# A change to a kernel

A Trainium2 kernel in raw Bass. Each change is traced through the code before it is run; then its result is given, and at the end why.

## The inputs

The reference program's inputs, by name, type and shape:

~~~text
L0_attn_x: float32 [4, 512, 256]
L0_attn_pre_norm_w: float32 [256]
L0_attn_w_a: float32 [256, 256]
L0_attn_w_i: float32 [256, 256]
L0_attn_w_v: float32 [256, 256]
L0_attn_out_proj_w: float32 [256, 256]
L0_attn_decay_bias: float32 [256]
L0_attn_ffn_norm_w: float32 [256]
L0_attn_w_gate_up: float32 [256, 2048]
L0_attn_w_down: float32 [1024, 256]
L0_ffn_w_router: float32 [256, 8]
L0_ffn_w_fc: float32 [8, 256, 256]
L0_ffn_w_proj: float32 [8, 256, 256]
~~~

## The kernel

This version passes the check below. Parts that the changes do not touch are left out, as marked.

~~~python
import concourse.bass as bass
from concourse import mybir
from contextlib import ExitStack
ALU = mybir.AluOpType
ACT = mybir.ActivationFunctionType
F32 = mybir.dt.float32
F32R = mybir.dt.float32r
F16 = mybir.dt.float16
BF16 = mybir.dt.bfloat16
I32 = mybir.dt.int32
U32 = mybir.dt.uint32
AX = mybir.AxisListType
P = 128
SCAN = 64
LN_EPS = 1e-5
RMS_EPS = 1e-6
DECAY_MIN = 1e-10
GAIN_MIN = 1e-4
LOW = -3.0e38
KB = 1024
class Chain:
    def __init__(self, eng, sem):
        self.eng, self.sem, self.n = eng, sem, 0
    def step(self, ins):
        ins.then_inc(self.sem, 1)
        self.n += 1
        self.eng.wait_ge(self.sem, self.n)
def recurrent_moe_block(nc, x, pre_norm_w, w_a, w_i, w_v, out_proj_w, decay_bias, ffn_norm_w,
                        w_gate_up, w_down, w_router, w_fc, w_proj, out):
    B, S, D = x.shape
    E = w_router.shape[1]
    FF = w_down.shape[0]
    K = D // P
    J = S // P
    T = B * J
    M = FF // P
    TOP = 2
    XG = 4
    YB = 4
    N = T * P
    ROW = D + E
    NB = (TOP * T * P - E) // P + E
# ... lines 43 to 45 left out
    xh_dram = nc.dram_tensor("xh_dram", [N + P, ROW], F32, kind="Internal").ap()
    xh_t = xh_dram[0:N, 0:D].rearrange("(b j p) d -> b p j d", p=P, j=J)
    acc_dram = [nc.dram_tensor(f"acc{u}_dram", [N + P, D], F32, kind="Internal").ap() for u in range(2)]
    acc_t = [a[0:N].rearrange("(b j p) d -> b p j d", p=P, j=J) for a in acc_dram]
    with ExitStack() as ctx:
        def sem(name):
            return ctx.enter_context(nc.semaphore(name))
        ROOM = 212000
        arena = ctx.enter_context(nc.sbuf_tensor("arena", [P, ROOM // 4], F32))
        ORIGIN = nc.sbuf_base - ROOM
        top = [0]
        def room(size):
            at = top[0]
            top[0] = (at + size + 31) // 32 * 32
            assert top[0] <= ROOM, top[0]
            return at
        SIZE = {F32: 4, F32R: 4, F16: 2, BF16: 2, I32: 4, U32: 4}
        def put(name, shape, dt=F32, at=None):
            size = SIZE[dt]
            for n in shape[1:]:
                size *= n
            at = room(size) if at is None else at
            return nc.alloc_sbuf_tensor_at(name, shape, dt, offset=ORIGIN + at)
        pre_w, ffn_w, bias = put("pre_w", [P, K]), put("ffn_w", [P, K]), put("bias", [P, K])
        ident, ones = put("ident", [P, P]), put("ones", [P, P])
        before, ones_bf = put("before", [P, P], BF16), put("ones_bf", [P, P], BF16)
# ... lines 72 to 80 left out
        stats, mv = put("stats", [P, T, 6]), put("mv", [P, T, 2])
        tv, rn1, nb1, negm = put("tv", [P, T]), put("rn1", [P, T]), put("nb1", [P, T]), put("negm", [P, T])
        q, q2, qt = put("q", [P, T]), put("q2", [P, T]), put("qt", [P, T])
        prob = put("prob", [P, TOP, T])
# ... lines 85 to 90 left out
        def halves(name, shape, hi, lo):
            return put(name + "_hi", shape, F32R, hi), put(name + "_lo", shape, F32R, lo), put(name + "_raw", shape, F32, lo)
        Wgu = halves("Wgu", [P, K, 2 * FF], room(16 * KB), room(16 * KB))
        Wd = halves("Wd", [P, M, D], room(8 * KB), room(8 * KB))
        Wfc_hi_at, Wfc_lo_at = room(16 * KB), room(16 * KB)
        Wfc = halves("Wfc", [P, E, K, D], Wfc_hi_at, Wfc_lo_at)
        Wpj_hi_at, Wpj_lo_at = room(16 * KB), room(16 * KB)
        Wpj = halves("Wpj", [P, E, K, D], Wpj_hi_at, Wpj_lo_at)
        Waiv_at = Wpj_lo_at
        Waiv = halves("Waiv", [P, K, 3 * D], Waiv_at, Waiv_at + 6 * KB)
        Wo = put("Wo", [P, K, D])
        hT = [(put(f"hT{u}_hi", [P, K, S], F32R, at), put(f"hT{u}_lo", [P, K, S], F32R, at + 4 * KB))
              for u, at in enumerate((Wpj_hi_at, Wpj_hi_at + 8 * KB))]
        slot_at = [room(8 * KB) for _ in range(3)]
        dec = [put(f"dec{b}", [P, K, S], F32, slot_at[b % 3]) for b in range(B)]
        gi = [put(f"gi{b}", [P, K, S], F32, slot_at[b % 3] + 4 * KB) for b in range(B)]
        cum_at = room(4 * KB)
        cum = put("cum", [P, K, S], F32, cum_at)
        X = [put(f"X{b}", [P, J, D]) for b in range(B)]
        h2T_at = [room(8 * KB), slot_at[1]]
        h2T = [(put(f"h2T{u}_hi", [P, K, S], F32R, at), put(f"h2T{u}_lo", [P, K, S], F32R, at + 4 * KB))
               for u, at in enumerate(h2T_at)]
        gu_at = room(4 * KB)
        gu = [put(f"gu{u}", [P, S], F32, gu_at + 2 * KB * u) for u in range(2)]
        guT_at = room(8 * KB)
        gain = [put(f"gain{b}", [P, K, S], F32, at)
                for b, at in enumerate((cum_at, Wpj_hi_at, Wpj_hi_at + 4 * KB, cum_at))]
        guT = [(put(f"guT{u}_hi", [P, S], F32R, guT_at + 4 * KB * u),
                put(f"guT{u}_lo", [P, S], F32R, guT_at + 4 * KB * u + 2 * KB)) for u in range(2)]
        xhT = [put(f"xhT{u}", [P, K, S], F32, guT_at + 4 * KB * u) for u in range(2)]
        moe_at = room(20 * KB - 256)
        at_lane = put("at_lane", [P, TOP * T, P], F16, moe_at)
        zero = put("zero", [P, ROW], F32, moe_at)
        id_block = put("id_block", [P, TOP * T, NB + 1], F16, moe_at + 8 * KB)
        h2_first = put("h2_first", [P, J, D], F32, moe_at + 8 * KB + 2560)
        junk_first = put("junk_first", [P, J, D], BF16, moe_at + 8 * KB + 2560)
        over = [moe_at + 12 * KB + 2560]
        def small(name, shape, dt=F32):
            size = SIZE[dt]
            for n in shape[1:]:
                size *= n
            at = over[0]
            over[0] = (at + size + 31) // 32 * 32
            return put(name, shape, dt, at)
        logit, lg2, tmp = small("logit", [P, T, E]), small("lg2", [P, T, E]), small("tmp", [P, T, E])
        best, first = small("best", [P, TOP, T]), small("first", [P, TOP, T])
# ... lines 137 to 146 left out
        hi_f, lo_f = small("hi_f", [P, TOP * T]), small("lo_f", [P, TOP * T])
        assert over[0] <= moe_at + 20 * KB - 256
        over = [Wpj_lo_at + 12 * KB]
        at_block = small("at_block", [P, TOP * T, NB + 1], F16)
        past, expert_f = small("past", [P, NB + 1, E]), small("expert_f", [P, NB + 1])
        assert over[0] <= Wpj_lo_at + 16 * KB
        over = [moe_at]
        xg = [small(f"xg{u}", [P, ROW]) for u in range(XG)]
        xgT = [(small(f"xgT{u}_hi", [P, K, P], F32R), small(f"xgT{u}_lo", [P, K, P], F32R)) for u in range(2)]
        act_e = [small(f"act_e{u}", [P, D]) for u in range(2)]
        aT = [(small(f"aT{u}_hi", [P, K, P], F32R), small(f"aT{u}_lo", [P, K, P], F32R)) for u in range(2)]
        yb = [small(f"yb{u}", [P, D]) for u in range(YB)]
        assert over[0] <= moe_at + 20 * KB - 256
        h2 = [h2_first] + [put("h2", [P, J, D], F32, cum_at)] * (B - 1)
        junk = [junk_first] + [put("junk", [P, J, D], BF16, cum_at)] * (B - 1)
        ps = ctx.enter_context(nc.psum_tensor("ps", [P, 8, 512], F32))
        x_loaded = [sem(f"x_loaded{b}") for b in range(B)]
        small_loaded, router_loaded, wo_loaded = sem("small_loaded"), sem("router_loaded"), sem("wo_loaded")
        consts_ready = sem("consts_ready")
        w_hi, w_lo, we_lo = sem("w_hi"), sem("w_lo"), sem("we_lo")
        dve_chain, pool_chain = sem("dve_chain"), sem("pool_chain")
        var_ready, rstd_ready, xh_ready = sem("var_ready"), sem("rstd_ready"), sem("xh_ready")
        xh_stored = [sem(f"xh_stored{b}") for b in range(B)]
        xT_done, hT_hi, hT_split, xhT_copied = sem("xT_done"), sem("hT_hi"), sem("hT_split"), sem("xhT_copied")
        logit_done, logit_copied = sem("logit_done"), sem("logit_copied")
        q2_ready, q_ready = sem("q2_ready"), sem("q_ready")
        zero_row, zero_stored = sem("zero_row"), sem("zero_stored")
        x_copied = sem("x_copied")
        aiv_done, a_ready, ig_ready, iv_ready = sem("aiv_done"), sem("a_ready"), sem("ig_ready"), sem("iv_ready")
        square_ready, sqrt_ready, signal_ready, rec_ready = (sem("square_ready"), sem("sqrt_ready"),
                                                             sem("signal_ready"), sem("rec_ready"))
# ... lines 178 to 194 left out
        def rows(w):
            return w.rearrange("(k p) n -> p k n", p=P)
# ... lines 197 to 205 left out
        FFN_FIRST, FFN_ALL = 6, len(pieces)
# ... lines 207 to 210 left out
        ALL = len(pieces)
        UNDER_SCAN, UNDER_ROUTING = ALL - 4, ALL - 1
        w_loaded = [sem(f"w_loaded{n}") for n in range(ALL)]
        TX, LOGIT = 0, 7
        T1, T2, FC, PJ = 2, 3, 6, 7
        DOWN = 4
        def rec_bank(b, n):
            return 2 + (6 * b + n) % 5
        def rec_taken(b, n):
            return (a_ready, ig_ready, iv_ready)[n // 2], K * b + n % 2 + 1
        FIRST = 4
        LAST = 19
        PROJECT = {5: 1, 9: 2, 15: 3}
        TURN = {6: 1, 12: 2, 18: 3}
        def first_block(d):
            return sum((3 if e == LAST else 2) + (e in PROJECT) + (e in TURN) for e in range(FIRST, d))
        def blocks_of(d):
            return range(first_block(d), first_block(d) + (3 if d == LAST else 2))
        def block_after(d):
            return first_block(d) + 2
        assert blocks_of(LAST)[-1] == NB - 1
        def added(i):
            return y_added[i % 2], 16 * (i // 2 + 1)
        def gu_bank(d):
            if d < FIRST:
                return 2 * ((d + 1) % 2)
            return 0 if d <= LAST else 2 * ((d - LAST) % 2)
        def gu_bank_before(d):
            for e in range(d - 1, -1, -1):
                if gu_bank(e) == gu_bank(d):
                    return e
            return None
        PRODUCTS = ((0, 0), (0, 1), (1, 0))
        block = ctx.enter_context(nc.Block())
        @block.sync
        def _(sp):
            def load_x(b):
                sp.dma_start(X[b][:, :, :], x_t[b]).then_inc(x_loaded[b], 16)
            def load_piece(n):
                sp.dma_start(pieces[n][1][2], pieces[n][0]).then_inc(w_loaded[n], 16)
# ... lines 251 to 267 left out
            sp.dma_start(acc_dram[0][0:N], x.rearrange("b s d -> (b s) d")).then_inc(x_copied, 16)
            sp.wait_ge(aiv_done, 6 * B)
            for n in range(UNDER_SCAN, UNDER_ROUTING):
                load_piece(n)
# ... lines 272 to 286 left out
        def _(pe):
            def product(dst, lhs, rhs, start, stop, group=False):
                return nc.tensor.matmul(dst, lhs, rhs, start=start, stop=stop, skip_group_check=group)
            def keep_clock(n, bank):
                for _ in range(n):
                    nc.tensor.matmul(ps[:, bank, 0:P], ones_bf[:, :], before[:, :], start=True, stop=True)
            def transpose_tokens(src, bank, done):
                for k in range(K):
                    for j in range(J):
                        last = nc.tensor.transpose(ps[:, bank + k, j * P:(j + 1) * P],
                                                   src[:, j, k * P:(k + 1) * P], ident[:, :])
                last.then_inc(done, 1)
            def transpose_x(c):
                pe.wait_ge(xh_ready, c + 1)
                if c:
                    pe.wait_ge(xhT_copied, c)
                transpose_tokens(X[c], TX, xT_done)
            def logits(c):
                pe.wait_ge(xhT_copied, c + 1)
                if c == 0:
                    pe.wait_ge(router_loaded, 16)
                for j in range(J):
                    t = J * c + j
                    for k in range(K):
                        last = nc.tensor.matmul(ps[:, LOGIT, t * E:(t + 1) * E], xhT[c % 2][:, k, j * P:(j + 1) * P],
                                                Wr[:, k, :], start=k == 0, stop=k == K - 1)
                last.then_inc(logit_done, 1)
            def aiv(b, n):
                what, r = n // 2, n % 2
                if n == 0:
                    pe.wait_ge(hT_split, K * (b + 1))
                    if b == 0:
                        pe.wait_ge(w_lo, 3)
                p = 6 * b + n - 5
                if p >= 0:
                    pe.wait_ge(*rec_taken(p // 6, p % 6))
                col = what * D + r * P
                for m, (l, h) in enumerate(PRODUCTS):
                    for k in range(K):
                        last = product(ps[:, rec_bank(b, n), :], Waiv[l][:, k, col:col + P], hT[b % 2][h][:, k, :],
                                       m + k == 0, m == 2 and k == K - 1)
                last.then_inc(aiv_done, 1)
            def output_projection(b, side):
                if side == 0:
                    pe.wait_ge(rec_ready, K * (b + 1))
                    if b == 0:
                        pe.wait_ge(wo_loaded, 16)
                        pe.wait_ge(xhT_copied, B)
                    else:
                        pe.wait_ge(*[(gu_ready, d + 1) for d in PROJECT if PROJECT[d] == b][0])
                for j in (2 * side, 2 * side + 1):
                    for k in range(K):
                        last = nc.tensor.matmul(ps[:, side, (j % 2) * D:(j % 2 + 1) * D],
                                                dec[b][:, k, j * P:(j + 1) * P], Wo[:, k, :], start=k == 0, stop=k == K - 1)
                last.then_inc(o_done, 1)
            def transpose_h2(b, k):
                if k == 0:
                    pe.wait_ge(h2_ready, b + 1)
                    if b == 0:
                        pe.wait_ge(x1_done, J)
                    else:
                        pe.wait_ge(*[(gu_ready, d + 1) for d in TURN if TURN[d] == b][0])
                for j in range(J):
                    last = nc.tensor.transpose(ps[:, k, j * P:(j + 1) * P], h2[b][:, j, k * P:(k + 1) * P], ident[:, :])
                last.then_inc(h2T_done, 1)
            def count():
                pe.wait_ge(both_ready, 1)
                bothv = both[:, :, :].rearrange("p e t -> p (e t)")
                nc.tensor.matmul(ps[:, 7, 0:E * T], before[:, :], bothv, start=True, stop=True)
                nc.tensor.matmul(ps[:, 7, E * T:2 * E * T], ones_bf[:, :], bothv, start=True, stop=True).then_inc(count_done, 1)
            def slots():
                pe.wait_ge(a_ready, K * B)
                for k in range(TOP):
                    pe.wait_ge(block_ready, k + 1)
                    pe.wait_ge(lane_ready, 2 * k + 2)
                    for n in range(k * T, (k + 1) * T):
                        last = nc.tensor.matmul(ps[:, 6, 0:NB + 1], at_lane[:, n, :], id_block[:, n, :],
                                                start=n == 0, stop=n == TOP * T - 1)
                last.then_inc(slots_done, 1)
# ... lines 366 to 396 left out
            def down(d, js=range(J)):
# ... lines 398 to 404 left out
                for j in js:
                    for n, (l, h) in enumerate(PRODUCTS):
                        last = product(ps[:, DOWN + j // 2, (j % 2) * D:(j % 2 + 1) * D],
                                       guT[d % 2][l][:, j * P:(j + 1) * P], Wd[h][:, m, :],
                                       m == 0 and j % 2 == 0 and n == 0, m == M - 1 and n == 2, True)
                if js[-1] == J - 1:
                    last.then_inc(down_done, 1)
            pe.wait_ge(consts_ready, 1)
            keep_clock(56, 7)
            transpose_x(0)
            keep_clock(24, 7)
            for n in range(4):
                aiv(0, n)
            transpose_x(1)
            aiv(0, 4)
            aiv(0, 5)
            logits(0)
            aiv(1, 0)
            aiv(1, 1)
            transpose_x(2)
            for n in range(2, 4):
                aiv(1, n)
            logits(1)
            for n in range(4, 6):
                aiv(1, n)
            transpose_x(3)
            logits(2)
            output_projection(0, 0)
            output_projection(0, 1)
            logits(3)
            for n in range(4):
                aiv(2, n)
            count()
            transpose_h2(0, 0)
            transpose_h2(0, 1)
            aiv(2, 4)
            aiv(2, 5)
            for n in range(6):
                aiv(3, n)
            for d in range(FIRST):
                gate_up(d, 0)
                gate_up(d, 1)
                if d == 2:
                    slots()
                if d:
                    down(d - 1)
# ... lines 451 to 453 left out
            def load_experts(i):
                n = min(XG, NB - i)
                regs = sets[i // XG % 2][:n]
                pe.reg_load(regs, expert_u[0:1, i:i + n])
                for v, reg in enumerate(regs):
                    expert[i + v] = pe.snap(reg, min_val=0, max_val=E - 1)
            def block_transpose(bank, src, done):
                for k in range(K):
                    last = nc.tensor.transpose(ps[:, bank, k * P:(k + 1) * P], src[:, k * P:(k + 1) * P], ident[:, :])
                last.then_inc(done, 1)
            def layer(bank, lhs, w, v, done):
                for n, (l, h) in enumerate(PRODUCTS):
                    for k in range(K):
                        last = product(ps[:, bank, 0:D], lhs[l][:, k, :], w[h][:, v, k, :],
                                       n + k == 0, n == 2 and k == K - 1)
                last.then_inc(done, 1)
# ... lines 470 to 542 left out
        def _(act):
            A = nc.scalar
            def weights_hi(n):
                if n == UNDER_SCAN:
                    act.wait_ge(aiv_done, 6 * B)
                    act.wait_ge(signal_ready, K * 3)
                act.wait_ge(w_loaded[n], 16)
                A.activation(pieces[n][1][0], pieces[n][1][2], ACT.Copy).then_inc(w_hi, 1)
            def normalise_x(c):
                act.wait_ge(rstd_ready, c + 1)
                for j in range(J):
                    t = J * c + j
                    last = A.activation(X[c][:, j, :], X[c][:, j, :], ACT.Identity, scale=rn1[:, t:t + 1],
                                        bias=nb1[:, t:t + 1])
                last.then_inc(xh_ready, 1)
            def store_xh(c):
                act.wait_ge(xh_ready, c + 1)
                act.dma_start(xh_t[c], X[c][:, :, :]).then_inc(xh_stored[c], 16)
            def split_h(c):
                act.wait_ge(xT_done, c + 1)
                if c == 0:
                    act.wait_ge(small_loaded, 48)
                if c >= 2:
                    act.wait_ge(aiv_done, 6 * (c - 1))
                for k in range(K):
                    A.activation(hT[c % 2][0][:, k, :], ps[:, TX + k, :], ACT.Copy,
                                 scale=pre_w[:, k:k + 1]).then_inc(hT_hi, 1)
            def copy_xh(c):
                act.wait_ge(hT_split, K * (c + 1))
                if c >= 2:
                    act.wait_ge(logit_done, c - 1)
                A.activation(xhT[c % 2][:, :, :], ps[:, TX:TX + 2, :], ACT.Copy).then_inc(xhT_copied, 1)
            def decay(b, r):
                act.wait_ge(aiv_done, 6 * b + r + 1)
                if b == 3:
                    act.wait_ge(o_done, 2)
                A.activation(dec[b][:, r, :], ps[:, rec_bank(b, r), :], ACT.Sigmoid, bias=bias[:, r:r + 1]).then_inc(a_ready, 1)
            def input_gate(b, r):
                act.wait_ge(aiv_done, 6 * b + 3 + r)
                A.activation(gi[b][:, r, :], ps[:, rec_bank(b, 2 + r), :], ACT.Sigmoid).then_inc(ig_ready, 1)
            def decay_squares(b):
                for r in range(K):
                    act.wait_ge(a_ready, K * b + r + 1)
                    if b in (1, 2):
                        act.wait_ge(aiv_done, 6 * 3)
                    if b == 3:
                        act.wait_ge(rec_ready, r + 1)
                    A.activation(gain[b][:, r, :], dec[b][:, r, :], ACT.Square).then_inc(square_ready, 1)
            def gains(b):
                for r in range(K):
                    act.wait_ge(square_ready, K * b + r + 1)
                    A.activation(gain[b][:, r, :], gain[b][:, r, :], ACT.Sqrt, scale=-1.0,
                                 bias=one[:, 0:1]).then_inc(sqrt_ready, 1)
            def squares(b):
                for j in range(J):
                    act.wait_ge(x1_done, J * b + j + 1)
                    last = A.activation(junk[b][:, j, :], X[b][:, j, :], ACT.Square, accum_out=ssq[:, J * b + j:J * b + j + 1])
                last.then_inc(ssq_ready, 1)
            def normalise(b):
                act.wait_ge(rn2_ready, b + 1)
                for j in range(J):
                    last = A.activation(h2[b][:, j, :], X[b][:, j, :], ACT.Copy, scale=rn2[:, J * b + j:J * b + j + 1])
                last.then_inc(h2_ready, 1)
            def split_h2(b):
                if b >= 2:
                    act.wait_ge(u_done, M * (b - 1))
                for k in range(K):
                    act.wait_ge(h2T_done, K * b + k + 1)
                    A.activation(h2T[b % 2][0][:, k, :], ps[:, k, :], ACT.Copy,
                                 scale=ffn_w[:, k:k + 1]).then_inc(h2T_hi, 1)
            def probabilities():
                act.wait_ge(gap_ready, 1)
                for k, sign in enumerate((1.0, -1.0)):
                    A.activation(prob[:, k, :], gap[:, :], ACT.Sigmoid, scale=sign).then_inc(prob_ready, 1)
            def gate(d):
                act.wait_ge(g_done, d + 1)
                if d >= 2:
                    act.wait_ge(gu_split, d - 1)
                A.activation(gu[d % 2][:, :], ps[:, gu_bank(d), :], ACT.Sigmoid if d < 2 else ACT.Silu).then_inc(sg_ready, 1)
            def split_gu(d):
                act.wait_ge(gu_ready, d + 1)
                if d >= 2:
                    act.wait_ge(down_done, d - 1)
                if d < 2:
                    act.wait_ge(logit_done, B)
                A.activation(guT[d % 2][0][:, :], gu[d % 2][:, :], ACT.Copy).then_inc(gu_hi, 1)
            flat = "p k n -> p (k n)"
            def block_in(i):
                act.wait_ge(t1_done, i + 1)
                if i >= 2:
                    act.wait_ge(fc_done, i - 1)
                A.activation(xgT[i % 2][0][:, :, :].rearrange(flat), ps[:, T1, 0:D], ACT.Copy).then_inc(xg_hi, 1)
            def block_y(i):
                act.wait_ge(pj_done, i + 1)
                act.wait_ge(p_ready, i + 1)
                if i >= YB:
                    act.wait_ge(*added(i - YB))
                A.activation(yb[i % YB][:, :], ps[:, PJ, 0:D], ACT.Copy,
                             scale=p_slot[:, i % 4:i % 4 + 1]).then_inc(y_ready, 1)
            def block_middle(i):
                act.wait_ge(t2_done, i + 1)
                if i >= 2:
                    act.wait_ge(pj_done, i - 1)
                A.activation(aT[i % 2][0][:, :, :].rearrange(flat), ps[:, T2, 0:D], ACT.Copy).then_inc(a_hi, 1)
            def block_relu(i):
                act.wait_ge(fc_done, i + 1)
                if i >= 2:
                    act.wait_ge(t2_done, i - 1)
                A.activation(act_e[i % 2][:, :], ps[:, FC, 0:D], ACT.Relu).then_inc(relu_done, 1)
            act.wait_ge(consts_ready, 1)
            for dst, src in ((pre_w, pre_norm_w), (ffn_w, ffn_norm_w), (bias, decay_bias)):
                act.dma_start(dst[:, :], src.rearrange("(k p) -> p k", p=P),
                              allow_slow_non_contiguous=True).then_inc(small_loaded, 16)
            for n in range(3):
                weights_hi(n)
            normalise_x(0)
            store_xh(0)
            normalise_x(1)
            split_h(0)
            copy_xh(0)
            store_xh(1)
            decay(0, 0)
            decay(0, 1)
            normalise_x(2)
            input_gate(0, 0)
            input_gate(0, 1)
            split_h(1)
            decay_squares(0)
            gains(0)
            copy_xh(1)
            store_xh(2)
            normalise_x(3)
            decay(1, 0)
            decay(1, 1)
            split_h(2)
            copy_xh(2)
            store_xh(3)
            input_gate(1, 0)
            input_gate(1, 1)
            split_h(3)
            copy_xh(3)
            weights_hi(3)
            squares(0)
            weights_hi(4)
            normalise(0)
            decay(2, 0)
            decay(2, 1)
            weights_hi(5)
            input_gate(2, 0)
            input_gate(2, 1)
            split_h2(0)
            decay_squares(1)
            decay_squares(2)
            decay(3, 0)
            decay(3, 1)
            probabilities()
            weights_hi(6)
            input_gate(3, 0)
            input_gate(3, 1)
            weights_hi(7)
            gate(0)
            decay_squares(3)
            weights_hi(8)
            split_gu(0)
            gate(1)
# ... lines 708 to 755 left out
        def _(dve):
            chain = Chain(dve, dve_chain)
            V = nc.vector
            def statistics(c):
                dve.wait_ge(x_loaded[c], 16)
                for t in range(J * c, J * (c + 1)):
                    last = V.bn_stats(stats[:, t, :], X[c][:, t % J, :])
                chain.step(last)
                for t in range(J * c, J * (c + 1)):
                    last = V.bn_aggr(mv[:, t, :], stats[:, t, :])
                chain.step(last)
                V.tensor_scalar(negm[:, J * c:J * (c + 1)], mv[:, J * c:J * (c + 1), 0], -1.0, None, ALU.mult)
                V.tensor_scalar(tv[:, J * c:J * (c + 1)], mv[:, J * c:J * (c + 1), 1], 1.0 + RMS_EPS,
                                LN_EPS * RMS_EPS, ALU.mult, ALU.add).then_inc(var_ready, 1)
            def split_h(c):
                for k in range(K):
                    dve.wait_ge(hT_hi, K * c + k + 1)
                    V.scalar_tensor_tensor(out=hT[c % 2][1][:, k, :], in0=ps[:, TX + k, :], scalar=pre_w[:, k:k + 1],
                                           in1=hT[c % 2][0][:, k, :].bitcast(F32), op0=ALU.mult,
                                           op1=ALU.subtract).then_inc(hT_split, 1)
            def scales():
                chain.step(V.tensor_scalar(q2[:, :], mv[:, :, 1], LN_EPS, None, ALU.add))
                chain.step(V.reciprocal(qt[:, :], q2[:, :]))
                chain.step(V.tensor_tensor(qt[:, :], qt[:, :], mv[:, :, 1], ALU.mult))
                V.tensor_scalar(q2[:, :], qt[:, :], RMS_EPS, None, ALU.add).then_inc(q2_ready, 1)
            def gated_value(b, r):
                dve.wait_ge(ig_ready, K * b + r + 1)
                dve.wait_ge(aiv_done, 6 * b + 5 + r)
                V.tensor_tensor(gi[b][:, r, :], gi[b][:, r, :], ps[:, rec_bank(b, 4 + r), :], ALU.mult).then_inc(iv_ready, 1)
            def signal(b, r):
                dve.wait_ge(sqrt_ready, K * b + r + 1)
                dve.wait_ge(iv_ready, K * b + r + 1)
                V.scalar_tensor_tensor(out=gi[b][:, r, :], in0=gain[b][:, r, :], scalar=GAIN_MIN, in1=gi[b][:, r, :],
                                       op0=ALU.max, op1=ALU.mult).then_inc(signal_ready, 1)
            def cumulate(b, r):
                dve.wait_ge(square_ready, K * b + r + 1)
                dve.wait_ge(signal_ready, K * (3 if b == 1 else b) + r + 1)
                if b >= 2:
                    dve.wait_ge(h2T_done, K * b)
                chain.step(V.tensor_scalar(dec[b][:, r, :], dec[b][:, r, :], DECAY_MIN, None, ALU.max))
                chain.step(V.tensor_tensor_scan(cum[:, r, :], restart[:, :], dec[b][:, r, :], 0.0, ALU.max, ALU.mult))
            def recur(b, r):
                chain.step(V.scalar_tensor_tensor(out=gi[b][:, r, :], in0=cum[:, r, :], scalar=1.0, in1=gi[b][:, r, :],
                                                  op0=ALU.min, op1=ALU.mult))
                V.tensor_tensor_scan(dec[b][:, r, :], dec[b][:, r, :], gi[b][:, r, :], 0.0,
                                     ALU.mult, ALU.add).then_inc(rec_ready, 1)
            def add_residual(b, side):
                dve.wait_ge(q_ready, 1)
                dve.wait_ge(xh_stored[b], 16)
                dve.wait_ge(o_done, 2 * b + side + 1)
                for j in (2 * side, 2 * side + 1):
                    V.scalar_tensor_tensor(out=X[b][:, j, :], in0=X[b][:, j, :], scalar=q[:, J * b + j:J * b + j + 1],
                                           in1=ps[:, side, (j % 2) * D:(j % 2 + 1) * D],
                                           op0=ALU.mult, op1=ALU.add).then_inc(x1_done, 1)
            def split_h2(b):
                for k in range(K):
                    dve.wait_ge(h2T_hi, K * b + k + 1)
                    V.scalar_tensor_tensor(out=h2T[b % 2][1][:, k, :], in0=ps[:, k, :], scalar=ffn_w[:, k:k + 1],
                                           in1=h2T[b % 2][0][:, k, :].bitcast(F32), op0=ALU.mult,
                                           op1=ALU.subtract).then_inc(h2T_split, 1)
            def take_logits():
                dve.wait_ge(logit_done, B)
                ins = V.tensor_copy(logit[:, :, :], ps[:, LOGIT, 0:T * E].rearrange("p (t e) -> p t e", e=E))
                ins.then_inc(logit_copied, 1)
            def top_two():
                dve.wait_ge(logit_copied, 1)
                te = [P, T, E]
                rank_te = rank8[:, None, :].to_broadcast(te)
                work = logit
                for k in range(TOP):
                    chain.step(V.tensor_reduce(best[:, k, :], work[:, :, :], AX.X, ALU.max))
                    chain.step(V.tensor_tensor(tmp[:, :, :], work[:, :, :], best[:, k, :, None].to_broadcast(te),
                                               ALU.is_equal))
                    chain.step(V.tensor_tensor(tmp[:, :, :], tmp[:, :, :], rank_te, ALU.mult))
                    chain.step(V.tensor_reduce(first[:, k, :], tmp[:, :, :], AX.X, ALU.max))
                    chain.step(V.tensor_tensor(mask[:, k, :, :], rank_te, first[:, k, :, None].to_broadcast(te),
                                               ALU.is_equal))
                    if k == 0:
                        chain.step(V.scalar_tensor_tensor(out=lg2[:, :, :], in0=mask[:, 0, :, :], scalar=LOW,
                                                          in1=logit[:, :, :], op0=ALU.mult, op1=ALU.add))
                        work = lg2
                V.tensor_tensor(both[:, :, :].rearrange("p e t -> p t e"), mask[:, 0, :, :], mask[:, 1, :, :],
                                ALU.add).then_inc(both_ready, 1)
                dve.wait_ge(q_ready, 1)
                chain.step(V.tensor_tensor(gap[:, :], best[:, 0, :], best[:, 1, :], ALU.subtract))
                V.tensor_tensor(gap[:, :], gap[:, :], q[:, :], ALU.mult).then_inc(gap_ready, 1)
            def take_counts():
                dve.wait_ge(count_done, 1)
                flat = "p e t -> p (e t)"
                before_ps, count_ps = ps[:, 7, 0:E * T], ps[:, 7, E * T:2 * E * T]
                chain.step(V.tensor_tensor_scan(upto[:, :, :].rearrange(flat), ones[:, :], count_ps, 0.0,
                                                ALU.mult, ALU.add))
                chain.step(V.tensor_tensor(upto[:, :, :].rearrange(flat), upto[:, :, :].rearrange(flat), count_ps,
                                           ALU.subtract))
                V.tensor_tensor(slot[:, :, :].rearrange(flat), upto[:, :, :].rearrange(flat), before_ps, ALU.add)
                ins = V.tensor_reduce(cnt_e[:, :], count_ps.rearrange("p (e t) -> p e t", t=T), AX.X, ALU.add)
                ins.then_inc(count_taken, 1)
            def place_tokens():
                dve.wait_ge(count_taken, 1)
                chain.step(V.tensor_scalar(cnt_i[:, :], cnt_e[:, :], float(P - 1), None, ALU.add))
                chain.step(V.tensor_scalar(nblk_i[:, :], cnt_i[:, :], 7, None, ALU.logical_shift_right))
                chain.step(V.tensor_copy(nblk[:, :], nblk_i[:, :]))
                chain.step(V.tensor_tensor_scan(blk_end[:, :], ones[:, 0:E], nblk[:, :], 0.0, ALU.mult, ALU.add))
                chain.step(V.tensor_tensor(shift[:, :], blk_end[:, :], nblk[:, :], ALU.subtract))
                chain.step(V.scalar_tensor_tensor(out=shift[:, :], in0=shift[:, :], scalar=float(P),
                                                  in1=upto[:, :, 0], op0=ALU.mult, op1=ALU.subtract))
                chain.step(V.tensor_tensor(slot[:, :, :], slot[:, :, :], shift[:, :, None].to_broadcast([P, E, T]),
                                           ALU.add))
                for k in range(TOP):
                    last = V.tensor_tensor(picked[:, k, :, :], mask[:, k, :, :],
                                           slot[:, :, :].rearrange("p e t -> p t e"), ALU.mult)
                chain.step(last)
                chain.step(V.tensor_reduce(slot_f[:, :], picked[:, :, :, :].rearrange("p k t e -> p (k t) e"),
                                           AX.X, ALU.add))
                chain.step(V.tensor_copy(slot_i[:, :], slot_f[:, :]))
                V.tensor_scalar(hi_i[:, :], slot_i[:, :], 7, None, ALU.logical_shift_right)
                chain.step(V.tensor_scalar(lo_i[:, :], slot_i[:, :], P - 1, None, ALU.bitwise_and))
                V.tensor_copy(hi_f[:, :], hi_i[:, :])
                chain.step(V.tensor_copy(lo_f[:, :], lo_i[:, :]))
            def blocks(k):
                tb = [P, T, NB + 1]
                mine = slice(k * T, (k + 1) * T)
                chain.step(V.tensor_tensor(at_block[:, mine, :], lane16[:, None, 0:NB + 1].to_broadcast(tb),
                                           hi_f[:, mine, None].to_broadcast(tb), ALU.is_equal))
                V.tensor_tensor(id_block[:, mine, :], at_block[:, mine, :],
                                token[:, :, None].to_broadcast(tb), ALU.mult).then_inc(block_ready, 1)
            def lanes(part):
                if part == 0:
                    dve.wait_ge(zero_stored, 48)
                n = TOP * T // 4
                mine = slice(part * n, (part + 1) * n)
                V.tensor_tensor(at_lane[:, mine, :], lane16[:, None, :].to_broadcast([P, n, P]),
                                lo_f[:, mine, None].to_broadcast([P, n, P]), ALU.is_equal).then_inc(lane_ready, 1)
            def experts():
                be = [P, NB + 1, E]
                chain.step(V.tensor_tensor(past[:, :, :], blk_end[:, None, :].to_broadcast(be),
                                           lane[:, 0:NB + 1, None].to_broadcast(be), ALU.is_le))
                chain.step(V.tensor_reduce(expert_f[:, :], past[:, :, :], AX.X, ALU.add))
                V.tensor_scalar(expert_u[:, :], expert_f[:, :], float(E - 1), None, ALU.min)
                V.tensor_scalar(one_of[:, :, 0], past[:, :, 0], -1.0, 1.0, ALU.mult, ALU.add)
                V.tensor_tensor(one_of[:, :, 1:E], past[:, :, 0:E - 1], past[:, :, 1:E],
                                ALU.subtract).then_inc(experts_ready, 1)
            def token_weights():
                dve.wait_ge(prob_ready, TOP)
# ... lines 900 to 907 left out
            def block_list():
                dve.wait_ge(slots_done, 1)
                chain.step(V.tensor_scalar(row_of[:, :], ps[:, 6, 0:NB + 1], 0.0, lane_p[:, 0:1], ALU.is_equal,
                                           ALU.mult))
                V.scalar_tensor_tensor(out=gather_u[:, :], in0=ps[:, 6, 0:NB + 1], scalar=float(N), in1=row_of[:, :],
                                       op0=ALU.add, op1=ALU.add).then_inc(routed, 1)
            def weights_lo(n):
                dve.wait_ge(w_hi, n + 1)
                hi, lo, raw = pieces[n][1]
                V.tensor_tensor(lo, raw, hi.bitcast(F32), ALU.subtract).then_inc(we_lo, 1)
            def gate(d):
                dve.wait_ge(sg_ready, d + 1)
                chain.step(V.tensor_tensor(gu[d % 2][:, :], gu[d % 2][:, :], ps[:, gu_bank(d), :], ALU.mult))
            def up(d):
                if d >= 2:
                    dve.wait_ge(sg_ready, d + 1)
                dve.wait_ge(u_done, d + 1)
                V.tensor_tensor(gu[d % 2][:, :], gu[d % 2][:, :], ps[:, gu_bank(d) + 1, :],
                                ALU.mult).then_inc(gu_ready, 1)
            def split_gu(d):
                dve.wait_ge(gu_hi, d + 1)
                V.tensor_tensor(guT[d % 2][1][:, :], gu[d % 2][:, :], guT[d % 2][0][:, :].bitcast(F32),
                                ALU.subtract).then_inc(gu_split, 1)
            def take_down(b):
                dve.wait_ge(h2_ready, b + 1)
                dve.wait_ge(down_done, M * (b + 1))
                for side in range(2):
                    two = X[b][:, 2 * side:2 * side + 2, :].rearrange("p j d -> p (j d)")
                    last = V.tensor_tensor(two, two, ps[:, DOWN + side, :], ALU.add)
                last.then_inc(down_added, 1)
            def add_down(b):
                dve.wait_ge(acc_added[b], 32)
                dve.wait_ge(down_done, M * (b + 1))
                for side in range(2):
                    two = X[b][:, 2 * side:2 * side + 2, :].rearrange("p j d -> p (j d)")
                    V.tensor_tensor(two, two, ps[:, DOWN + side, :], ALU.add).then_inc(out_ready, 1)
            def block_weight(i):
                dve.wait_ge(t1_done, i + 1)
                if i >= 2:
                    dve.wait_ge(p_ready, i - 1)
                if i >= 4:
                    dve.wait_ge(y_ready, i - 3)
                V.scalar_tensor_tensor(out=picks[:, i % 2, :], in0=xg[i % XG][:, D:ROW], scalar=1.0,
                                       in1=one_of[:, i, :], op0=ALU.mult, op1=ALU.mult,
                                       accum_out=p_slot[:, i % 4:i % 4 + 1]).then_inc(p_ready, 1)
            flat = "p k n -> p (k n)"
            def block_in(i):
                dve.wait_ge(xg_hi, i + 1)
                V.tensor_tensor(xgT[i % 2][1][:, :, :].rearrange(flat), ps[:, T1, 0:D],
                                xgT[i % 2][0][:, :, :].rearrange(flat).bitcast(F32), ALU.subtract).then_inc(xg_split, 1)
            def block_square(i):
                dve.wait_ge(relu_done, i + 1)
                V.tensor_tensor(act_e[i % 2][:, :], ps[:, FC, 0:D], act_e[i % 2][:, :], ALU.mult).then_inc(act_ready, 1)
            def block_middle(i):
                dve.wait_ge(a_hi, i + 1)
                V.tensor_tensor(aT[i % 2][1][:, :, :].rearrange(flat), ps[:, T2, 0:D],
                                aT[i % 2][0][:, :, :].rearrange(flat).bitcast(F32), ALU.subtract).then_inc(a_split, 1)
            statistics(0)
            statistics(1)
            split_h(0)
            statistics(2)
            dve.wait_ge(consts_ready, 1)
            V.tensor_copy(lane16[:, :], lane_i[:, :])
            V.tensor_copy(token[:, :], token_i[:, :])
            chain.step(V.tensor_copy(lane[:, :], lane_i[:, :]))
            V.tensor_scalar(lane_p[:, :], token[:, 0:1], float(N), None, ALU.add)
            chain.step(V.tensor_scalar(rank8[:, :], lane[:, 0:E], -1.0, float(E), ALU.mult, ALU.add))
            statistics(3)
            split_h(1)
            gated_value(0, 0)
            gated_value(0, 1)
            scales()
            signal(0, 0)
            signal(0, 1)
            cumulate(0, 0)
            recur(0, 0)
            split_h(2)
            cumulate(0, 1)
            recur(0, 1)
            split_h(3)
            gated_value(1, 0)
            gated_value(1, 1)
            add_residual(0, 0)
            add_residual(0, 1)
            take_logits()
            top_two()
            take_counts()
            place_tokens()
            split_h2(0)
            gated_value(2, 0)
            gated_value(2, 1)
            blocks(0)
            blocks(1)
            gated_value(3, 0)
            gated_value(3, 1)
            lanes(0)
# ... lines 1004 to 1083 left out
        def _(pool):
            chain = Chain(pool, pool_chain)
            G = nc.gpsimd
# ... lines 1087 to 1103 left out
            def root_x(c):
                pool.wait_ge(var_ready, c + 1)
                mine = slice(J * c, J * (c + 1))
                chain.step(G.tensor_tensor(rn1[:, mine], tv[:, mine], minus_half[:, mine], ALU.pow))
                G.tensor_tensor(nb1[:, mine], rn1[:, mine], negm[:, mine], ALU.mult).then_inc(rstd_ready, 1)
            def root_q():
                pool.wait_ge(q2_ready, 1)
                G.tensor_tensor(q[:, :], q2[:, :], half[:, :], ALU.pow).then_inc(q_ready, 1)
            def root_h2(b):
                pool.wait_ge(ssq_ready, b + 1)
                mine = slice(J * b, J * (b + 1))
                chain.step(G.tensor_scalar(sn[:, mine], ssq[:, mine], 1.0 / D, RMS_EPS, ALU.mult, ALU.add))
                G.tensor_tensor(rn2[:, mine], sn[:, mine], minus_half[:, mine], ALU.pow).then_inc(rn2_ready, 1)
            def weights_lo(n):
                pool.wait_ge(w_hi, n + 1)
                hi, lo, raw = pieces[n][1]
                G.tensor_tensor(lo, raw, hi.bitcast(F32), ALU.subtract).then_inc(w_lo, 1)
            def gather(i):
                if i >= XG:
                    pool.wait_ge(t1_done, i - XG + 1)
                    pool.wait_ge(p_ready, i - XG + 1)
                pool.indirect_dma_start(out=xg[i % XG][:, :], out_offset=None, in_=xh_dram,
                                        in_offset=bass.IndirectOffsetOnAxis(ap=gather_u[:, i:i + 1], axis=0)
                                        ).then_inc(xg_loaded[i % XG], 16)
            def scatter(i):
                pool.wait_ge(y_ready, i + 1)
                if i >= 2:
                    pool.wait_ge(*added(i - 2))
                pool.indirect_dma_start(out=acc_dram[i % 2], in_=yb[i % YB][:, :], in_offset=None, compute_op=ALU.add,
                                        out_offset=bass.IndirectOffsetOnAxis(ap=gather_u[:, i:i + 1], axis=0)
                                        ).then_inc(y_added[i % 2], 16)
            def add_sum(u, b):
                pool.dma_start(X[b][:, :, :], acc_t[u][b], accum_op=ALU.add).then_inc(acc_added[b], 16)
# ... lines 1137 to 1184 left out
_INS = ["L0_attn_x", "L0_attn_pre_norm_w", "L0_attn_w_a", "L0_attn_w_i", "L0_attn_w_v", "L0_attn_out_proj_w",
        "L0_attn_decay_bias", "L0_attn_ffn_norm_w", "L0_attn_w_gate_up", "L0_attn_w_down", "L0_ffn_w_router",
        "L0_ffn_w_fc", "L0_ffn_w_proj"]
_OUTS = [((4, 512, 256), "float32")]
def kernel(**inputs):
# ... lines 1190 to 1195 left out
    for name in _INS:
        a = _np.ascontiguousarray(inputs[name])
        arrays[f"in_{name}_dram"] = a
        args.append(nc.dram_tensor(f"in_{name}_dram", a.shape, _mybir.dt.from_np(a.dtype), kind="ExternalInput").ap())
    for i, (shape, dtype) in enumerate(_OUTS):
        dt = _mybir.dt.from_np(_np.dtype(dtype))
        args.append(nc.dram_tensor(f"out_{i}_dram", shape, dt, kind="ExternalOutput").ap())
# ... lines 1203 to 1207 left out
~~~

## The check

Each version is built for the chip and then run in the instruction-level simulator with its race detector on. The run must end, and the outputs must be finite and agree with the reference within bounds. A version can fail by a data race, a semaphore race, a deadlock, NaN or inf, wrong values, a read of memory that it has not written, or a refusal by the build. The simulator fills memory that was never written with NaN and refuses most reads of bytes that still belong to an earlier tile.

## Change 1, to the kernel above

~~~diff
--- before.py
+++ after.py
@@ -413,32 +413,32 @@
             keep_clock(56, 7)
             transpose_x(0)
             keep_clock(24, 7)
-            for n in range(4):
-                aiv(0, n)
+            aiv(0, 0)
+            aiv(0, 1)
             transpose_x(1)
+            aiv(0, 2)
+            aiv(0, 3)
+            logits(0)
             aiv(0, 4)
             aiv(0, 5)
-            logits(0)
+            transpose_x(2)
             aiv(1, 0)
+            logits(1)
             aiv(1, 1)
-            transpose_x(2)
-            for n in range(2, 4):
-                aiv(1, n)
-            logits(1)
-            for n in range(4, 6):
-                aiv(1, n)
             transpose_x(3)
             logits(2)
+            aiv(1, 2)
+            logits(3)
+            aiv(1, 3)
             output_projection(0, 0)
             output_projection(0, 1)
-            logits(3)
-            for n in range(4):
+            aiv(1, 4)
+            aiv(1, 5)
+            count()
+            for n in range(6):
                 aiv(2, n)
-            count()
             transpose_h2(0, 0)
             transpose_h2(0, 1)
-            aiv(2, 4)
-            aiv(2, 5)
             for n in range(6):
                 aiv(3, n)
             for d in range(FIRST):
@@ -657,37 +657,35 @@
                 weights_hi(n)
             normalise_x(0)
             store_xh(0)
-            normalise_x(1)
             split_h(0)
             copy_xh(0)
+            normalise_x(1)
             store_xh(1)
             decay(0, 0)
             decay(0, 1)
-            normalise_x(2)
+            split_h(1)
+            copy_xh(1)
             input_gate(0, 0)
             input_gate(0, 1)
-            split_h(1)
+            store_xh(2)
             decay_squares(0)
+            split_h(2)
             gains(0)
-            copy_xh(1)
-            store_xh(2)
-            normalise_x(3)
+            copy_xh(2)
+            store_xh(3)
+            split_h(3)
+            copy_xh(3)
             decay(1, 0)
             decay(1, 1)
-            split_h(2)
-            copy_xh(2)
-            store_xh(3)
+            weights_hi(3)
             input_gate(1, 0)
             input_gate(1, 1)
-            split_h(3)
-            copy_xh(3)
-            weights_hi(3)
+            weights_hi(4)
+            weights_hi(5)
             squares(0)
-            weights_hi(4)
-            normalise(0)
             decay(2, 0)
             decay(2, 1)
-            weights_hi(5)
+            normalise(0)
             input_gate(2, 0)
             input_gate(2, 1)
             split_h2(0)
@@ -767,6 +765,13 @@
                 V.tensor_scalar(negm[:, J * c:J * (c + 1)], mv[:, J * c:J * (c + 1), 0], -1.0, None, ALU.mult)
                 V.tensor_scalar(tv[:, J * c:J * (c + 1)], mv[:, J * c:J * (c + 1), 1], 1.0 + RMS_EPS,
                                 LN_EPS * RMS_EPS, ALU.mult, ALU.add).then_inc(var_ready, 1)
+            def normalise_x(c):
+                dve.wait_ge(rstd_ready, c + 1)
+                for j in range(J):
+                    t = J * c + j
+                    last = V.tensor_scalar(X[c][:, j, :], X[c][:, j, :], mv[:, t, 0:1], rn1[:, t:t + 1],
+                                           ALU.subtract, ALU.mult)
+                last.then_inc(xh_ready, 1)
             def split_h(c):
                 for k in range(K):
                     dve.wait_ge(hT_hi, K * c + k + 1)
@@ -973,25 +978,27 @@
             V.tensor_scalar(lane_p[:, :], token[:, 0:1], float(N), None, ALU.add)
             chain.step(V.tensor_scalar(rank8[:, :], lane[:, 0:E], -1.0, float(E), ALU.mult, ALU.add))
             statistics(3)
+            normalise_x(2)
             split_h(1)
+            normalise_x(3)
+            scales()
             gated_value(0, 0)
             gated_value(0, 1)
-            scales()
+            split_h(2)
             signal(0, 0)
             signal(0, 1)
             cumulate(0, 0)
             recur(0, 0)
-            split_h(2)
+            split_h(3)
             cumulate(0, 1)
             recur(0, 1)
-            split_h(3)
+            take_logits()
+            top_two()
             gated_value(1, 0)
             gated_value(1, 1)
+            take_counts()
             add_residual(0, 0)
             add_residual(0, 1)
-            take_logits()
-            top_two()
-            take_counts()
             place_tokens()
             split_h2(0)
             gated_value(2, 0)
~~~

### Trace

1. Hunks in order.
- PE order: `transpose_x`, `aiv`, `logits`, `output_projection` and `count` are interleaved anew (banks 0, 1, 2-6, 7; `aiv_done`, `xT_done`, `logit_done`).
- ACT order: `split_h`/`copy_xh` move earlier, `normalise_x(2)` and `normalise_x(3)` leave ACT, `weights_hi(3..5)`, `squares(0)` and `normalise(0)` shift.
- DVE gains a function `normalise_x(c)` that writes `X[c]` and increments `xh_ready`.
- DVE order: it calls `normalise_x(2)` and `normalise_x(3)`; `scales`, `split_h`, `take_logits`, `top_two`, `take_counts` and `add_residual(0, ·)` move.

2. New DVE operands. `V.tensor_scalar(X[c][:, j, :], X[c][:, j, :], mv[:, t, 0:1], rn1[:, t:t + 1], ALU.subtract, ALU.mult)` computes (x − mean)·rn1. ACT computes x·rn1 + nb1, with nb1 = rn1·negm and negm = −mean, so the formulas match. Both pointer scalars are F32 and `[P, 1]`, and the Trainium skill's VectorE page asks that two such scalars share a dtype. `mv` is written by `bn_aggr` under `chain.step`. `rn1` is written by Pool and stepped before `nb1`, whose increment raises `rstd_ready`; the function waits for `c + 1`. The operand is legal and its inputs are ready.

3. Does `xh_ready` still mean what its waits assume? It now counts ACT for c = 0, 1 and DVE for c = 2, 3. PE uses `pe.wait_ge(xh_ready, c + 1)`; ACT uses the same count before `store_xh(c)`.
- DVE reaches `normalise_x(2)` after `statistics(0)`, `statistics(1)`, `split_h(0)`, `statistics(2)`, the constants and `statistics(3)`.
- Its last link to ACT is `split_h(0)`, which waits for `hT_hi` 2.
- ACT's `normalise_x(1)` now stands after `split_h(0)` and `copy_xh(0)`, so `hT_hi` does not cover it.
- `rstd_ready` 3 comes from Pool after `var_ready` 3, which asks nothing of ACT's `normalise_x(1)`.
So DVE's increment for c = 2 could bring `xh_ready` to 2 before ACT's for c = 1, and `transpose_x(1)` could then read `X[1]` unnormalised. Whether a given run takes that order depends on timing, but no printed line excludes it. This is a real semaphore hazard.

4. PE order, first trips. `rec_bank(b, n)` is 2 + (6b + n) % 5.
- `aiv(0, 0)` to `aiv(0, 4)` use banks 2-6 with p < 0.
- `aiv(0, 5)` has p = 0, bank 2, and waits for `a_ready` 1 from `decay(0, 0)`, which needs `aiv_done` 1.
- `aiv(1, 0)` waits for `a_ready` 2 and `hT_split` 4.
- `aiv(1, 1)` has p = 2 and waits for `ig_ready` 1.
- `transpose_x(2)` waits for `xhT_copied` 2. On ACT, `copy_xh(1)` now follows the two decays and `split_h(1)`, and needs DVE `split_h(1)`, which follows DVE `normalise_x(2)`.
None of these waits asks for something later on its own chain, so PE passes `logits(1)` and `aiv(1, 1)`.

5. Middle trip, `transpose_x(3)`. It waits for `xh_ready` 4 and `xhT_copied` 3.
- ACT runs `input_gate(0, ·)`, `store_xh(2)`, `decay_squares(0)`, then `split_h(2)`.
- `split_h(2)` waits for `xT_done` 3 and `act.wait_ge(aiv_done, 6 * (c - 1))`, which is 6. PE has issued all six of `aiv(0, ·)` before `transpose_x(2)`.
- `gains(0)` needs only ACT's squares.
- `copy_xh(2)` waits for `hT_split` 6 and `logit_done` 1. DVE `split_h(2)` follows `normalise_x(3)`, `scales` and the gated values for b = 0, whose `ig_ready` 2 and `aiv_done` 6 are met.
`transpose_x(3)` and `logits(2)` therefore proceed.

6. Last trip, `logits(3)`. The new PE order after `transpose_x(3)` is `logits(2)`, `aiv(1, 2)`, `logits(3)`, `aiv(1, 3)`, the projections for b = 0, `aiv(1, 4)`, `aiv(1, 5)`.
- `aiv(1, 2)` has p = 3 and waits for `ig_ready` 2, which is met.
- `aiv_done` is then 6 + 3 = 9.
- `logits(3)` opens with `pe.wait_ge(xhT_copied, c + 1)`, which is 4.
- The fourth increment comes from ACT `copy_xh(3)`, which stands after `split_h(3)` on ACT.
- `split_h(3)` executes `act.wait_ge(aiv_done, 6 * (c - 1))` = 12, because it overwrites `hT[1]`, still read by `aiv(1, ·)`.
- `aiv_done` 12 needs `aiv(1, 3)`, `aiv(1, 4)` and `aiv(1, 5)`, all behind `logits(3)` on PE.

7. Can anything else break that cycle? `aiv_done` is incremented only by `last.then_inc(aiv_done, 1)` in PE's `aiv`, among the printed lines. `xhT_copied` is incremented only by ACT's `copy_xh`. Both streams issue their own waits in program order. PE stands at `xhT_copied` ≥ 4 with value 3, and ACT stands at `aiv_done` ≥ 12 with value 9. In the earlier order, `aiv(1, 4)` and `aiv(1, 5)` came before `transpose_x(3)`, so 12 was reached before `split_h(3)` and the cycle did not exist. The cycle holds on every schedule.

8. Remaining places, briefly. DVE would stop at its second `split_h(3)`, waiting for `hT_hi` 7, since ACT never passes its wait. The work after it (`take_logits`, `add_residual(0, ·)`) is not reached. `store_xh(2)` and `store_xh(3)` keep their wait on `xh_ready`, but with the two-engine count of step 3. `gate_up`, `down` and `token_weights` are partly left out and lie after the stop.

9. Weighing. Two faults stand. The two-engine count on `xh_ready` (step 3) is an ordering hazard that a run may or may not expose, and it is the rival verdict because it lies earlier in the program. The cycle of steps 6 and 7 is certain: `logits(3)` on PE waits for `copy_xh(3)`, behind `split_h(3)`, which waits for `aiv(1, 5)`, behind `logits(3)`. The forecast is a deadlock, with the semaphore race second.

Verdict before the run: it deadlocks (chance of passing: 2 in 100).

### Result

The version failed with a semaphore race.

~~~text
SemaphoreRace: DVE (I-4486) increments semaphore 115:xh_ready from 2 to 3 and is not ordered after Activation (I-3530)'s wait for it >= 2, which can be met by Activation (I-3528) (incremented it to 2) and also by this update: on hardware the wait may pass after either.
~~~

## Trying a fix

Step 3 found this: DVE's increment to 3 is `normalise_x(2)`, the Activation wait for 2 is in `store_xh(1)`, and Activation's increment to 2 is `normalise_x(1)`. DVE must first wait for `c` counts. The cycle of step 6 also needs mending.

~~~diff
--- before.py
+++ after.py
@@ -429,10 +429,10 @@
             logits(2)
             aiv(1, 2)
+            aiv(1, 3)
+            aiv(1, 4)
+            aiv(1, 5)
             logits(3)
-            aiv(1, 3)
             output_projection(0, 0)
             output_projection(0, 1)
-            aiv(1, 4)
-            aiv(1, 5)
             count()
             for n in range(6):
@@ -674,8 +674,8 @@
             copy_xh(2)
             store_xh(3)
+            decay(1, 0)
+            decay(1, 1)
             split_h(3)
             copy_xh(3)
-            decay(1, 0)
-            decay(1, 1)
             weights_hi(3)
             input_gate(1, 0)
@@ -768,4 +768,5 @@
             def normalise_x(c):
                 dve.wait_ge(rstd_ready, c + 1)
+                dve.wait_ge(xh_ready, c)
                 for j in range(J):
                     t = J * c + j
~~~

DVE's increments now follow Activation's first two. All of `aiv(1, n)` precedes the PE waits for `xhT_copied` 4, in `logits(3)` and `output_projection(0, 0)`. `aiv(1, 5)` waits for `a_ready` 3, so `decay(1, 0)` moves before `split_h(3)`, which waits for `aiv_done` 12. The printed waits then close no cycle. The remaining risk is a left-out Pool or SP order that clashes with the moved work; a pass is likely. Chance of passing: 86 in 100.

The patched version passed the check.

The pass confirms the three hunks together, not on a chip; none was run alone, and no run showed the deadlock that the first two are meant to remove. The new wait cures the race. It gives up DVE's freedom to normalise `X[2]` before ACT finishes `X[1]`; at `c` = 3 it asks only for DVE's own count. The other hunks give up `logits(3)` and the projections between the products, and the place of `split_h(3)` before the decays.

## Why change 1 failed

A wait for at least a count is safe from an increment it did not count when that increment is ordered after the wait, or after the increments that the wait counted. DVE's first one was ordered after neither; `dve.wait_ge(xh_ready, c)` orders it after the counted ones. In the first kernel ACT alone ran `normalise_x`, so one engine's program order protected the shared count.

A chip could be harmed: by the code, `store_xh(1)` or `transpose_x(1)` may read `X[1]` before normalisation ends. That order was not run.

The trace in hindsight. Step 3 found the fault; step 9 misranked it by calling it a hazard "that a run may or may not expose". That assumed the detector needs the bad order to happen. It checks ordering, so the missing link was enough. The update to 3 also comes before the deadlock: `transpose_x(2)` needs it, and PE reaches `logits(3)` only after that. Step 3 named only `transpose_x(1)` as victim, and not `store_xh(1)`.

The cycle of steps 6 and 7 recounts correctly (`aiv_done` at 9, wait for 12) but was not run, as the race stopped the check. Those steps missed other links, among them two that each close a cycle of its own. `aiv(1, 5)` waits for `a_ready` 3 from `decay(1, 0)`, which stood behind `split_h(3)` on ACT. `output_projection(0, 0)` waits for `xhT_copied` 4 and stood before `aiv(1, 4)` on PE. Moving `logits(3)` alone would not have been enough; the patched version moves all three.

Step 8 is wrong on "second `split_h(3)`": DVE calls it once, and `hT_hi` 7 is its first wait.

To carry over. When a change moves some increments of a counting semaphore to another engine, check that each increment of that semaphore, moved or not, is ordered after every wait for a lower count, or after the increments which that wait counts. If one is ordered after neither, rank the semaphore race ahead of a deadlock that the program meets later.
